# A change to a kernel

A Trainium2 kernel in raw Bass. Each change is traced through the code before it is run; then its result is given, and at the end why.

## The reference

~~~python
import numpy as np
import jax
import jax.numpy as jnp
def _softmax(x, axis=-1):
    return jax.nn.softmax(x, axis=axis)
def _gelu(x):
    return jax.nn.gelu(x, approximate=True)
def _silu(x):
    return jax.nn.silu(x)
def _sigmoid(x):
    return jax.nn.sigmoid(x)
def _layernorm(x, axis=-1, eps=1e-05):
    m = jnp.mean(x, axis=axis, keepdims=True)
    v = jnp.var(x, axis=axis, keepdims=True)
    return (x - m) / jnp.sqrt(v + eps)
def _scatter_add(tgt, idx, src, axis=0):
    return tgt.at[idx].add(src)
def _segment_sum(src, seg, n):
    return jax.ops.segment_sum(src, seg, n)
kernel_name = 'mk_prb_d1_jaxref_r4_0ad9c4'
def setup_inputs(seed: int=0):
    np.random.seed(seed)
    _w = jnp.asarray
    def _L0_attn_setup():
        import jax, jax.numpy as jnp
        import numpy as np
        NUM_HEADS = 16
        PHI = 1.6180339887
        STRIDE = 4
        LOCAL = 8
        def _strided_allowed(S):
            i = jnp.arange(S)[:, None]
            j = jnp.arange(S)[None, :]
            return (j % STRIDE == 0) | (jnp.abs(i - j) <= LOCAL)
        key = jax.random.key(seed)
        ks = jax.random.split(key, 6)
        B, S, H = (2, 512, 256)
        scale = H ** (-0.5)
        x = jax.random.normal(ks[0], (B, S, H), jnp.float32)
        q_w = jax.random.normal(ks[1], (H, H), jnp.float32) * scale
        k_w = jax.random.normal(ks[2], (H, H), jnp.float32) * scale
        v_w = jax.random.normal(ks[3], (H, H), jnp.float32) * scale
        o_w = jax.random.normal(ks[4], (H, H), jnp.float32) * scale
        o_b = jax.random.normal(ks[5], (H,), jnp.float32) * 0.01
        unity_scale = jnp.asarray(PHI, jnp.float32)
        return {'x': x, 'q_w': q_w, 'k_w': k_w, 'v_w': v_w, 'o_w': o_w, 'o_b': o_b, 'unity_scale': unity_scale}
    _L0_attn_in = _L0_attn_setup()
    def _L0_ffn_setup():
        import jax, jax.numpy as jnp
        import numpy as np
        FP8_MAX = 448.0
        key = jax.random.key(seed)
        k_x, k_w, k_b = jax.random.split(key, 3)
        B, S, IN, OUT = (4, 2048, 256, 256)
        x = jax.random.normal(k_x, (B, S, IN), dtype=jnp.float32)
        w_fp32 = jax.random.normal(k_w, (OUT, IN), dtype=jnp.float32)
        weight_fp8 = w_fp32.astype(jnp.float8_e4m3fn).astype(jnp.float32)
        bias = jax.random.normal(k_b, (OUT,), dtype=jnp.float32)
        input_scale = jnp.ones((1,), dtype=jnp.float32)
        weight_scale = jnp.ones((1,), dtype=jnp.float32)
        return {'x': x, 'weight_fp8': weight_fp8, 'bias': bias, 'input_scale': input_scale, 'weight_scale': weight_scale}
    _L0_ffn_in = _L0_ffn_setup()
    _d = {'L0_attn_x': _L0_attn_in['x'], 'L0_attn_q_w': _L0_attn_in['q_w'], 'L0_attn_k_w': _L0_attn_in['k_w'], 'L0_attn_v_w': _L0_attn_in['v_w'], 'L0_attn_o_w': _L0_attn_in['o_w'], 'L0_attn_o_b': _L0_attn_in['o_b'], 'L0_attn_unity_scale': _L0_attn_in['unity_scale'], 'L0_ffn_weight_fp8': _L0_ffn_in['weight_fp8'], 'L0_ffn_bias': _L0_ffn_in['bias'], 'L0_ffn_input_scale': _L0_ffn_in['input_scale'], 'L0_ffn_weight_scale': _L0_ffn_in['weight_scale']}
    _x0 = _d['L0_attn_x']
    _d['L0_attn_x'] = jax.random.normal(jax.random.fold_in(jax.random.key(seed), 1), (4, 2048, 256), dtype=_x0.dtype)
    del _x0
    return _d
def reference(L0_attn_x, L0_attn_q_w, L0_attn_k_w, L0_attn_v_w, L0_attn_o_w, L0_attn_o_b, L0_attn_unity_scale, L0_ffn_weight_fp8, L0_ffn_bias, L0_ffn_input_scale, L0_ffn_weight_scale):
    def _L0_attn_ref(x, q_w, k_w, v_w, o_w, o_b, unity_scale):
        import jax, jax.numpy as jnp
        import numpy as np
        NUM_HEADS = 16
        PHI = 1.6180339887
        STRIDE = 4
        LOCAL = 8
        def _strided_allowed(S):
            i = jnp.arange(S)[:, None]
            j = jnp.arange(S)[None, :]
            return (j % STRIDE == 0) | (jnp.abs(i - j) <= LOCAL)
        B, S, H = x.shape
        NH = NUM_HEADS
        D = H // NH
        q = (x @ q_w).reshape(B, S, NH, D).transpose(0, 2, 1, 3)
        k = (x @ k_w).reshape(B, S, NH, D).transpose(0, 2, 1, 3)
        v = (x @ v_w).reshape(B, S, NH, D).transpose(0, 2, 1, 3)
        q = q * jax.nn.sigmoid(unity_scale)
        scores = jnp.einsum('bhqd,bhkd->bhqk', q, k) / jnp.sqrt(jnp.asarray(D, x.dtype))
        allowed = _strided_allowed(S)
        scores = jnp.where(allowed, scores, -jnp.inf)
        attn = jax.nn.softmax(scores, axis=-1)
        out = jnp.einsum('bhqk,bhkd->bhqd', attn, v)
        out = out.transpose(0, 2, 1, 3).reshape(B, S, H)
        return out @ o_w + o_b
    def _L0_ffn_ref(x, weight_fp8, bias, input_scale, weight_scale):
        import jax, jax.numpy as jnp
        import numpy as np
        FP8_MAX = 448.0
        x_q = jnp.clip(x / input_scale, -FP8_MAX, FP8_MAX)
        x_dq = x_q.astype(jnp.float8_e4m3fn).astype(x.dtype) * input_scale
        w_dq = weight_fp8 * weight_scale
        out = jnp.einsum('bsi,oi->bso', x_dq, w_dq) + bias
        return out
    x = L0_attn_x
    xn = _layernorm(x, axis=-1)
    x = x + _L0_attn_ref(xn, L0_attn_q_w, L0_attn_k_w, L0_attn_v_w, L0_attn_o_w, L0_attn_o_b, L0_attn_unity_scale) + _L0_ffn_ref(xn, L0_ffn_weight_fp8, L0_ffn_bias, L0_ffn_input_scale, L0_ffn_weight_scale)
    return x
_drawn_inputs = setup_inputs
def setup_inputs(seed=0):
    import zlib
    import numpy as np
    out = dict(_drawn_inputs(seed))
    spreads = {}
    factors = {'L0_attn_q_w': 8.0,
     'L0_attn_k_w': 8.0,
     'L0_attn_v_w': 8.0,
     'L0_attn_o_w': 8.0,
     'L0_attn_o_b': 200.0,
     'L0_ffn_bias': 3.561}
    for name, (base, spread) in spreads.items():
        noise = np.random.default_rng([zlib.crc32(name.encode()), seed]).standard_normal(out[name].shape)
        drawn = base * np.exp(spread * noise) if base else spread * noise
        out[name] = jnp.asarray(drawn.astype(out[name].dtype))
    for name, factor in factors.items():
        out[name] = (out[name] * factor).astype(out[name].dtype)
    return out
~~~

## The kernel

This version passes the check below. Parts that the changes do not touch are left out, as marked.

~~~python
from contextlib import ExitStack
import concourse.bass as bass
from concourse import mybir
F32 = mybir.dt.float32
BF16 = mybir.dt.bfloat16
I32 = mybir.dt.int32
ALU = mybir.AluOpType
ACT = mybir.ActivationFunctionType
AX_X = mybir.AxisListType.X
B, S, H = 4, 2048, 256
NH, D = 16, 16
P = 128
KC = H // P
CH = 512
TT = CH // P
CPB = S // CH
G, HG = 4, 4
NIT = B * G
STEPS = NIT * CPB
STRIDE, LOCAL = 4, 8
NS = S // STRIDE
WIN = (P + 2 * LOCAL) // STRIDE * (STRIDE - 1)
WSTEP = P // STRIDE * (STRIDE - 1)
WPAD = LOCAL // STRIDE * (STRIDE - 1)
PARTS = 3
KR = 6 * D
KM = KR + PARTS
VW = 32
EPS = 1e-5
FP8_MAX = 448.0
FP8_MIN_NORMAL = 2.0 ** -6
# ... lines 32 to 37 stand in the diff
            return ctx.enter_context(nc.sbuf_tensor(name, shape, dt))
        def sem(name):
            return ctx.enter_context(nc.semaphore(name))
        ps = ctx.enter_context(nc.psum_tensor("ps_project", [P, 8, CH], F32))
        ps_q, ps_t, ps_k, ps_v = (ps[:, 2 * i:2 * i + 2, :] for i in range(4))
        ps_f = ps_t
        wq, wk, wv = (sb(n, [P, KC, H]) for n in ("wq", "wk", "wv"))
        w8 = sb("w8", [P, KC, H])
        w8_rest = sb("w8_rest", [P, KC, H])
        w8_parts = sb("w8_parts", [P, PARTS, KC, H], BF16)
# ... lines 48 to 54 stand in the diff
        mv = sb("mv", [P, TT, 2])
        var = sb("var", [P, TT])
        dev = sb("dev", [P, TT])
        newton = sb("newton", [P, 3, TT])
        rstd = sb("rstd", [P, TT])
        xn = sb("xn", [P, 2, TT, H])
# ... lines 61 to 72 stand in the diff
        v_set = sem("v_set")
        pads_stored = sem("pads_stored")
# ... lines 75 to 83 left out
        xnT_ready = sem("xnT_ready")
# ... lines 85 to 87 left out
        f_ready = sem("f_ready")
# ... lines 89 to 93 left out
        quant_chain = sem("quant_chain")
        power_ready = sem("power_ready")
        sum_ready = sem("sum_ready")
        y8_ready = sem("y8_ready")
        xb_ready = sem("xb_ready")
# ... lines 99 to 118 stand in the diff
            sp.dma_start(x_in[:, 0], x_rows[0]).then_inc(x_loaded[0], 16)
            sp.dma_start(scales[:, 0:1], io["input_scale"].partition_broadcast(P)).then_inc(c_loaded, 16)
            sp.dma_start(scales[:, 1:2], io["weight_scale"].partition_broadcast(P)).then_inc(c_loaded, 16)
            sp.dma_start(w8[:], io["w8T"].rearrange("(k p) f -> p k f", p=P)).then_inc(c_loaded, 16)
            sp.dma_start(bias[:], io["ffn_bias"].partition_broadcast(P)).then_inc(c_loaded, 16)
            sp.dma_start(bias_o[:], io["o_b"].partition_broadcast(P)).then_inc(c_loaded, 16)
# ... lines 125 to 136 stand in the diff
                    if n >= 0:
                        sp.wait_ge(xn_ready, c + 1)
                        sp.wait_ge(xb_ready, c + 1)
# ... lines 140 to 146 left out
                for w in range(2):
                    sp.wait_ge(lo_ready, 2 * c + w + 1)
                    for part in range(PARTS):
                        for side in range(2):
# ... lines 151 to 154 left out
                            for to, a, e in spans:
                                sp.dma_start(
                                    dram["qk"][w][bass.ds(b4 + side, 2, step=2), part, :, to:to + e - a]
                                    .rearrange("m r s -> r m s"),
                                    qk_parts[rows, k, w, part, :, a:e]).then_inc(qk_stored[k], 16)
                sp.wait_ge(v_copied, c + 1)
                for t in range(TT):
# ... lines 162 to 178 stand in the diff
            nc.gpsimd.memset(v_sb[:, 0, :, :, D:D + 1], 1.0).then_inc(v_set, 1)
            nc.gpsimd.memset(v_sb[:, 1, :, :, D:D + 1], 1.0).then_inc(v_set, 1)
            pool.wait_ge(bias_ready, 1)
            def body(j, n):
                c = CPB * j + n
                if isinstance(c, int) and c < 0:
# ... lines 185 to 193 stand in the diff
                pool.wait_ge(sum_ready, c + 1)
                if not (isinstance(c, int) and c < 2):
                    pool.wait_ge(f_ready, c - 1)
                nc.gpsimd.tensor_tensor(y8[:, k], quant[:], power[:], ALU.subtract).then_inc(y8_ready, 1)
            chunks(pool, body)
        @block.scalar
        def _(act):
            def body(j, n):
# ... lines 202 to 219 left out
                if main:
# ... lines 221 to 233 left out
                    nc.scalar.activation(qk_parts[:, k, 1, 1], rest[:, 1], ACT.Copy).then_inc(mid_ready, 1)
            chunks(act, body)
# ... lines 236 to 243 stand in the diff
            nc.vector.tensor_scalar(w8[:], w8[:], scales[:, 1:2], scales[:, 0:1], ALU.mult, ALU.mult).then_inc(setup, 1)
            dve.wait_ge(setup, 1)
            nc.vector.tensor_copy(w8_parts[:, 0], w8[:]).then_inc(setup, 1)
            dve.wait_ge(setup, 2)
            nc.vector.tensor_tensor(w8_rest[:], w8[:], w8_parts[:, 0], ALU.subtract).then_inc(setup, 1)
            dve.wait_ge(setup, 3)
# ... lines 250 to 255 stand in the diff
                main = not (isinstance(c, int) and c < 0)
                ahead = not (isinstance(c, int) and c + 1 > B * CPB - 1)
                done = 6 * (c + 1)
                if ahead:
                    dve.wait_ge(x_loaded[k1], 16 * (half(j, n + 1) + 1))
                    for t in range(TT):
                        last = nc.vector.bn_stats(stats[:, t], x_in[:, k1, t])
# ... lines 263 to 265 left out
                    for t in range(TT):
                        last = nc.vector.bn_aggr(mv[:, t], stats[:, t])
# ... lines 268 to 287 stand in the diff
                    dve.wait_ge(stat, done + 3)
                    nc.vector.tensor_tensor(newton[:, 1], newton[:, 0], newton[:, 0], ALU.mult).then_inc(stat, 1)
# ... lines 290 to 294 left out
                    nc.vector.tensor_tensor(rstd[:], newton[:, 1], newton[:, 0], ALU.mult).then_inc(setup, 1)
                    dve.wait_ge(setup, c + 6)
                    for t in range(TT):
# ... lines 298 to 303 stand in the diff
                        nc.vector.tensor_tensor(rest[:, w], src, qk_parts[:, k, w, 0],
                                                ALU.subtract).then_inc(rest_ready, 1)
                    for w in range(2):
# ... lines 307 to 320 stand in the diff
            def body(j, n):
                c = CPB * j + n
                k, k1 = n % 2, (n + 1) % 2
                main = not (isinstance(c, int) and c < 0)
# ... lines 325 to 380 left out
ROUNDS = NS // P + 1
SU = ROUNDS * HG
# ... lines 383 to 394 left out
def part_attend(nc, dram, keep):
    before = {FIRST: 0}
# ... lines 397 to 401 left out
        def at(self, d=0):
            return 2 * CPB * self.j + self.n + d
        def exists(self, d=0):
            return not isinstance(self.at(d), int) or 0 <= self.at(d) < STEPS
        def queries(self, d=0):
            return (self.n + d) % CPB
        def iteration(self, d=0):
            return 2 * self.j + (self.n + d) // CPB
        def parity(self, d=0):
            return (self.n + d) // CPB % 2
        def half_iteration(self, d=0):
            return self.j + (self.n + d) // CPB // 2
        def half(self, d=0):
            return CPB * self.j + (self.n + d) // 2
# ... lines 416 to 428 left out
    def steps(eng, body):
        for n in range(FIRST, 2):
            body(Step(0, n))
        with eng.Fori(0, (STEPS - 8) // 8) as j:
            for n in range(2, 10):
                body(Step(j, n))
        for n in range(STEPS - 6, LAST + 1):
            body(Step(0, n))
    with ExitStack() as ctx:
        def sb(name, shape, dt=F32):
            return ctx.enter_context(nc.sbuf_tensor(name, shape, dt))
        def sem(name):
            return ctx.enter_context(nc.semaphore(name))
        ps = ctx.enter_context(nc.psum_tensor("ps_attend", [P, 8, CH], F32))
# ... lines 443 to 450 stand in the diff
        peak = sb("peak", [P, 2, HG, TT])
        top = sb("top", [P, HG, TT])
# ... lines 453 to 456 left out
        attn = sb("attn", [P, 2, TT * HG, D])
        scale = sb("scale", [P, 2])
# ... lines 459 to 468 stand in the diff
        u_used = sem("u_used")
        top_chain = sem("top_chain")
# ... lines 471 to 479 left out
        def _(pool):
            for par in range(2):
                nc.gpsimd.memset(k_op[par][:, HG * S:], 0.0).then_inc(tails_set, 1)
                pool.wait_ge(tails_set, par + 1)
# ... lines 484 to 489 stand in the diff
                if ("negmax",) in st.units():
                    par, cols = st.n % 2, slice(st.queries(1) * CH, (st.queries(1) + 1) * CH)
                    sp.wait_ge(u_used, st.unit_named(0, ("negmax",)))
                    if st.n >= 1:
                        sp.wait_ge(negmax_loaded, 16 * st.at(0))
                    sp.dma_start(dram["negmax"][par].rearrange("k (t q) -> (k t) q", q=P),
                                   negmax_rows[0:HG * PARTS * TT, par]).then_inc(negmax_stored, 16)
                    sp.wait_ge(negmax_stored, 16 * st.at(2))
                    sp.dma_start(
                        q_op[st.parity(1)][KR:KM, :].rearrange("p (h s) -> p h s", h=HG)[:, :, cols],
                        dram["negmax"][par].rearrange("(h a) s -> a h s", a=PARTS)).then_inc(negmax_loaded, 16)
                if ("out",) in st.units():
                    sp.wait_ge(u_used, st.unit_named(0, ("out",)))
                    rows = slice(st.queries(-1) * CH, (st.queries(-1) + 1) * CH)
                    sp.dma_start(
                        dram["attn"][st.iteration(-1), rows, :].rearrange("(t p) w -> p t w", p=P),
                        attn[:, (st.n - 1) % 2].rearrange("p (t h) d -> p t (h d)", t=TT)).then_inc(attn_stored[(st.n - 1) % 2], 16)
            steps(sp, body)
            for k in range(2):
# ... lines 509 to 533 stand in the diff
                act.wait_ge(pv_done, ROUNDS * st.at())
                if st.n >= 3:
                    act.wait_ge(u_ready, st.unit_named(-2, ("out",)))
                nc.scalar.activation(out_rows[:, (st.n - 1) % 2], ps_o[(st.n - 1) % 2], ACT.Copy).then_inc(out_copied, 1)
            def body(st):
                for r in range(ROUNDS):
                    for h in range(HG):
                        if st.exists():
                            i = r * HG + h
                            act.wait_ge(s_ready, SU * st.at() + i + 1)
                            if h == 0 and st.n >= 1:
                                act.wait_ge(pv_done, ROUNDS * st.at(-1) + r + 1)
# ... lines 546 to 555 stand in the diff
            dve.wait_ge(scale_ready, 1)
            nc.vector.tensor_scalar(scale[:, 1:2], scale[:, 0:1], 0.5 * D ** -0.5, 0.5 * D ** -0.5, ALU.mult,
                                    ALU.add).then_inc(scale_ready, 1)
            def body(st):
                units = st.units()
                for i, unit in enumerate(units):
                    src = ps_v[i % 3]
# ... lines 563 to 603 left out
        def _(pe):
            def score(st, r, h):
# ... lines 606 to 613 left out
                elif st.n >= 1:
                    pe.wait_ge(exp_done, SU * st.at(-1) + {0: 19, 1: 20, 2: 18}[i])
                if r < ROUNDS - 1:
# ... lines 617 to 629 stand in the diff
                free = st.bank_free(i)
                if free is not None:
                    pe.wait_ge(u_used, free)
                if kind == "max":
                    q, k = q_op[st.parity(2)], k_op[st.parity(2)]
                    t, h = m // HG, m % HG
                    q0 = h * S + st.queries(2) * CH
# ... lines 637 to 643 left out
                        nc.tensor.matmul(bank[:, 0:TT * WIN], keep["ident_bf"][:], keep["max_mask"][:, mask],
                                         start=True, stop=False)
# ... lines 646 to 652 left out
                    ins = nc.tensor.matmul(bank[0:HG * PARTS * TT, 0:P], parts, keep["ident_bf"][:],
                                           start=True, stop=True)
# ... lines 655 to 660 left out
            def weigh(st, d, r):
# ... lines 662 to 667 left out
                if r < ROUNDS - 1:
                    pe.wait_ge(exp_done, SU * st.at(d) + (r + 1) * HG)
                    for h in range(HG):
# ... lines 671 to 677 stand in the diff
                            ins = nc.tensor.matmul(out[h * VW:(h + 1) * VW, t * P:(t + 1) * P],
                                                   v[0:WIN, tile, h * VW:(h + 1) * VW],
                                                   probs[0:WIN, r, h, t * P:(t + 1) * P],
                                                   start=False, stop=(t == TT - 1))
                ins.then_inc(pv_done, 1)
            def body(st):
                units = list(enumerate(st.units()))
                def next_unit():
                    i, u = units.pop(0)
                    unit(st, i, u[0], u[-1])
                for r in range(ROUNDS):
                    while units and units[0][1][0] != "max" and (
                            r >= (M_AT if units[0][1][0] == "negmax" else T_AT)):
                        next_unit()
                    for h in range(HG):
                        if st.exists():
                            score(st, r, h)
                        if units and units[0][1][0] == "max":
                            next_unit()
                    if r >= 2 and st.exists():
                        weigh(st, 0, r - 2)
                    if r < 2 and st.exists(-1):
                        weigh(st, -1, r + 3)
            pe.wait_ge(tails_set, 2)
            steps(pe, body)
def part_finish(nc, io, dram, keep, out):
    with ExitStack() as ctx:
        def sb(name, shape, dt=F32):
            return ctx.enter_context(nc.sbuf_tensor(name, shape, dt))
        def sem(name):
            return ctx.enter_context(nc.semaphore(name))
        ps = ctx.enter_context(nc.psum_tensor("ps_finish", [P, 8, CH], F32))
        ps_t = [ps[:, 2 * i:2 * i + 2] for i in range(2)]
# ... lines 711 to 765 stand in the diff
                        last = nc.tensor.matmul(ps_y[k][:, t // 2, t % 2 * H:(t % 2 + 1) * H],
                                                heads_T[:, k, i, t * P:(t + 1) * P], keep["wo"][:, i],
                                                start=(i == 0), stop=(i == KC - 1))
                last.then_inc(y_ready, 1)
            chunks(pe, body)
        @block.scalar
# ... lines 772 to 803 stand in the diff
    with ExitStack() as ctx:
        def sb(name, shape, dt=F32):
            return ctx.enter_context(nc.sbuf_tensor(name, shape, dt))
# ... lines 807 to 816 stand in the diff
        part_project(nc, io, dram, keep)
        part_attend(nc, dram, keep)
        part_finish(nc, io, dram, keep, out)
def kernel(L0_attn_x, L0_attn_q_w, L0_attn_k_w, L0_attn_v_w, L0_attn_o_w, L0_attn_o_b, L0_attn_unity_scale,
# ... lines 821 to 826 left out
    rel = STRIDE * (key // 3) + 1 + key % 3 - LOCAL
    near = np.abs(rel[:, None] - q[None, :]) <= LOCAL
# ... lines 829 to 835 stand in the diff
        return np.ascontiguousarray(w.transpose(0, 1, 2, 4, 3)).reshape(H, H)
    arrays = {
# ... lines 838 to 845 left out
        "ffn_bias": np.asarray(L0_ffn_bias),
        "input_scale": np.asarray(L0_ffn_input_scale),
# ... lines 848 to 854 stand in the diff
          for n, a in arrays.items()}
    out = nc.dram_tensor("out", [B, S, H], F32, kind="ExternalOutput").ap()
# ... lines 857 to 859 left out
~~~

## The check

Each version is built for the chip and then run in the instruction-level simulator with its race detector on. The run must end, and the outputs must be finite and agree with the reference within bounds. A version can fail by a data race, a semaphore race, a deadlock, NaN or inf, wrong values, a read of memory that it has not written, or a refusal by the build. The simulator fills memory that was never written with NaN and refuses most reads of bytes that still belong to an earlier tile. The race detector takes semaphore waits and drains, with what follows from them, as order. Queue order serves between TensorE's matmuls and transposes, except in the row-tile case below; on another engine it does not order a compute instruction's write after an earlier compute instruction's read, whatever the distance. It also counts as data races, when nothing orders them, two engines on one PSUM bank and 32-partition quadrant, reads included; two matmuls from different row tiles of one tiling mode into one bank and quadrant; and two Pool instructions in which different Q7 cores both read or both write the same 16 partitions, the cores being counted from each operand's start partition. A wait on an engine's compute instruction covers its earlier compute instructions. Most reads of SBUF or PSUM bytes last written under another tensor's name are refused, padding included.

## Change 1, to the kernel above

~~~diff
--- before.py
+++ after.py
@@ -32,6 +32,26 @@
 ROUND = 1.5 * 2.0 ** 20
 BIG = 1e30
 MASKS = 3
+def chunks(eng, body):
+    for n in range(-1, 3):
+        body(0, n)
+    with eng.Fori(0, B - 2) as j:
+        for n in range(3, 3 + CPB):
+            body(j, n)
+    for n in range(B * CPB - CPB - 1, B * CPB):
+        body(0, n)
+def load_qk(eng, dram, operands, it, par):
+    q, k = dram["qk"]
+    def rows(t, a, b):
+        return t[it, a:b].rearrange("a (r h) s -> (a r) (h s)", h=HG)
+    for op, cols, parts in (
+            ("k_op", (0, 3), rows(k, 0, 3)),
+            ("k_op", (3, 5), rows(k, 0, 2)),
+            ("k_op", (5, 6), rows(k, 0, 1)),
+            ("q_op", (0, 3), rows(q, 0, 1).partition_broadcast(3)),
+            ("q_op", (3, 5), rows(q, 1, 2).partition_broadcast(2)),
+            ("q_op", (5, 6), rows(q, 2, 3))):
+        eng.dma_start(operands[op][cols[0] * D:cols[1] * D, 0:HG * S], parts).then_inc(operands["qk_loaded"][par], 16)
 def part_project(nc, io, dram, keep):
     with ExitStack() as ctx:
         def sb(name, shape, dt=F32):
@@ -48,7 +68,6 @@
         bias = sb("bias", [P, H])
         bias_o = sb("bias_o", [P, H])
         scales = sb("scales", [P, 3])
-        zeros = sb("zeros", [NIT, LOCAL * HG * VW])
         x_in = sb("x_in", [P, 2, TT, H])
         stats = sb("stats", [P, TT, 6])
         counts = sb("counts", [P, TT])
@@ -61,12 +80,13 @@
         xnT = sb("xnT", [P, 2, KC, CH])
         qk_parts = sb("qk_parts", [P, 2, 2, PARTS, KC, CH], BF16)
         rest = sb("rest", [P, 2, KC, CH])
+        max_mask_f = rest[:].rearrange("p w i n -> p (w i n)")[:, 0:MASKS * TT * WIN].rearrange(
+            "p (m n) -> p m n", m=MASKS)
         v_sb = sb("v_sb", [P, 2, TT, NH, VW])
         quant = sb("quant", [P, KC, CH])
+        zeros = quant[0:NIT].rearrange("p i n -> p (i n)")[:, 0:LOCAL * HG * VW]
         power = sb("power", [P, KC, CH])
         y8 = sb("y8", [P, 2, KC, CH], BF16)
-        xb = sb("xb", [P, TT, H])
-        base = sb("base", [P, 2, TT, H])
         w_loaded = sem("w_loaded")
         c_loaded = sem("c_loaded")
         zeros_set = sem("zeros_set")
@@ -99,20 +119,11 @@
         base_ready = sem("base_ready")
         qk_stored = [sem(f"qk_stored{i}") for i in range(2)]
         v_stored = [sem(f"v_stored{i}") for i in range(2)]
-        base_stored = [sem(f"base_stored{i}") for i in range(2)]
         x_rows = io["x"].rearrange("b (c t p) f -> (b c) p t f", t=TT, p=P)
-        base_rows = dram["base"].rearrange("(c t p) f -> c p t f", t=TT, p=P)
+        base = keep["base"].rearrange("p (c t) f -> p c (t f)", t=TT)
         block = ctx.enter_context(nc.Block())
         def half(j, n):
             return CPB // 2 * j + n // 2
-        def chunks(eng, body):
-            for n in range(-1, 3):
-                body(0, n)
-            with eng.Fori(0, B - 2) as j:
-                for n in range(3, 3 + CPB):
-                    body(j, n)
-            for n in range(B * CPB - CPB - 1, B * CPB):
-                body(0, n)
         @block.sync
         def _(sp):
             sp.dma_start(keep["ident"][:], io["ident"]).then_inc(c_loaded, 16)
@@ -125,12 +136,12 @@
             for w, name in ((wq, "q_w"), (wk, "k_w"), (wv, "v_w")):
                 sp.dma_start(w[:], io[name].rearrange("(k p) f -> p k f", p=P)).then_inc(w_loaded, 16)
             sp.dma_start(keep["unity"][:], io["unity"].partition_broadcast(P)).then_inc(c_loaded, 16)
-            sp.dma_start(keep["max_mask_f"][:], io["max_mask"].rearrange("m p n -> p m n")).then_inc(c_loaded, 16)
-            sp.dma_start(keep["key_mask_f"][0:WIN], io["key_mask"].rearrange("m p n -> p m n")).then_inc(c_loaded, 16)
+            sp.dma_start(max_mask_f, io["max_mask"].rearrange("m p n -> p m n")).then_inc(c_loaded, 16)
+            sp.dma_start(keep["key_seen"][0:WIN], io["key_seen"].rearrange("m p n -> p m n")).then_inc(c_loaded, 16)
             sp.dma_start(keep["wo"][:], io["o_w"].rearrange("(k p) f -> p k f", p=P)).then_inc(c_loaded, 16)
             sp.wait_ge(zeros_set, 1)
             for edge in (0, LOCAL + S):
-                sp.dma_start(dram["v"][:, edge:edge + LOCAL, :], zeros[:]).then_inc(pads_stored, 16)
+                sp.dma_start(dram["v"][:, edge:edge + LOCAL, :].rearrange("i t w -> i (t w)"), zeros).then_inc(pads_stored, 16)
             def body(j, n):
                 c = CPB * j + n
                 if n >= -1 and not (isinstance(c, int) and c + 2 > B * CPB - 1):
@@ -162,17 +173,18 @@
                     row = LOCAL + cq * CH + t * P
                     sp.dma_start(dram["v"][bass.ds(b4, G), row:row + P, :].rearrange("g p w -> p g w"),
                                  v_sb[:, k, t].rearrange("p (g h) w -> p g (h w)", g=G)).then_inc(v_stored[k], 16)
-                sp.wait_ge(base_ready, c + 1)
-                sp.dma_start(base_rows[c], base[:, k]).then_inc(base_stored[k], 16)
+                if isinstance(c, int) and c == B * CPB - 2:
+                    for par in range(2):
+                        sp.wait_ge(qk_stored[par], 16 * 18 * (half(j, n) + 1 - par))
+                    load_qk(sp, dram, keep, 0, 0)
             chunks(sp, body)
             sp.wait_ge(pads_stored, 32)
             for k in range(2):
                 sp.wait_ge(qk_stored[k], 16 * 18 * B * CPB // 2)
                 sp.wait_ge(v_stored[k], 16 * TT * B * CPB // 2)
-                sp.wait_ge(base_stored[k], 16 * B * CPB // 2)
         @block.gpsimd
         def _(pool):
-            nc.gpsimd.memset(zeros[:], 0.0).then_inc(zeros_set, 1)
+            nc.gpsimd.memset(zeros, 0.0).then_inc(zeros_set, 1)
             nc.gpsimd.memset(v_sb[:, 0, :, :, D:VW], 0.0).then_inc(v_set, 1)
             nc.gpsimd.memset(v_sb[:, 1, :, :, D:VW], 0.0).then_inc(v_set, 1)
             pool.wait_ge(v_set, 2)
@@ -185,9 +197,8 @@
                     return
                 k = n % 2
                 pool.wait_ge(x_loaded[k], 16 * (half(j, n) + 1))
-                if not (isinstance(c, int) and c < 1):
-                    pool.wait_ge(base_ready, c)
-                nc.gpsimd.tensor_tensor(xb[:], x_in[:, k], bias[:].unsqueeze(1).broadcast_to([P, TT, H]),
+                nc.gpsimd.tensor_tensor(base[:, c].rearrange("p (t f) -> p t f", t=TT), x_in[:, k],
+                                        bias[:].unsqueeze(1).broadcast_to([P, TT, H]),
                                         ALU.add).then_inc(xb_ready, 1)
                 pool.wait_ge(power_ready, c + 1)
                 nc.gpsimd.tensor_tensor(quant[:], quant[:], power[:], ALU.add).then_inc(sum_ready, 1)
@@ -236,8 +247,7 @@
         @block.vector
         def _(dve):
             dve.wait_ge(c_loaded, 16 * 10)
-            nc.vector.tensor_copy(keep["max_mask"][:], keep["max_mask_f"][:])
-            nc.vector.tensor_copy(keep["key_mask"][0:WIN], keep["key_mask_f"][0:WIN])
+            nc.vector.tensor_copy(keep["max_mask"][:], max_mask_f)
             nc.vector.tensor_copy(keep["ident_bf"][:], keep["ident"][:])
             nc.vector.reciprocal(scales[:, 2:3], scales[:, 0:1])
             nc.vector.tensor_tensor(bias[:], bias[:], bias_o[:], ALU.add).then_inc(bias_ready, 1)
@@ -250,6 +260,11 @@
             nc.vector.tensor_copy(w8_parts[:, 1], w8_rest[:]).then_inc(setup, 1)
             dve.wait_ge(setup, 4)
             nc.vector.tensor_tensor(w8_parts[:, 2], w8_rest[:], w8_parts[:, 1], ALU.subtract).then_inc(w8_ready, 1)
+            def add_linear(c):
+                dve.wait_ge(f_ready, c + 1)
+                dve.wait_ge(xb_ready, c + 1)
+                nc.vector.tensor_tensor(base[:, c], ps_f.rearrange("p a f -> p (a f)"), base[:, c],
+                                        ALU.add).then_inc(base_ready, 1)
             def body(j, n):
                 c = CPB * j + n
                 k, k1 = n % 2, (n + 1) % 2
@@ -268,20 +283,6 @@
                     last.then_inc(stat, 1)
                     dve.wait_ge(stat, done + 2)
                     nc.vector.tensor_scalar(var[:], mv[:, :, 1], EPS, None, ALU.add).then_inc(var_ready, 1)
-                if main:
-                    dve.wait_ge(xnT_ready, c + 1)
-                    if not (isinstance(c, int) and c < 1):
-                        dve.wait_ge(y8_ready, c)
-                    nc.vector.tensor_scalar(quant[:], xnT[:, k], scales[:, 2:3], FP8_MAX, ALU.mult,
-                                            ALU.min).then_inc(quant_chain, 1)
-                    dve.wait_ge(quant_chain, 3 * c + 1)
-                    nc.vector.tensor_scalar(quant[:], quant[:], -FP8_MAX, None, ALU.max).then_inc(quant_chain, 1)
-                    dve.wait_ge(quant_chain, 3 * c + 2)
-                    nc.vector.tensor_scalar(power[:].bitcast(I32), quant[:].bitcast(I32), 0x7F800000, None,
-                                            ALU.bitwise_and).then_inc(quant_chain, 1)
-                    dve.wait_ge(quant_chain, 3 * c + 3)
-                    nc.vector.tensor_scalar(power[:], power[:], FP8_MIN_NORMAL, ROUND, ALU.max,
-                                            ALU.mult).then_inc(power_ready, 1)
                 if ahead:
                     dve.wait_ge(dev_ready, c + 2)
                     nc.vector.reciprocal(newton[:, 0], dev[:]).then_inc(stat, 1)
@@ -298,6 +299,24 @@
                         last = nc.vector.tensor_scalar(xn[:, k1, t], x_in[:, k1, t], mv[:, t, 0:1],
                                                        rstd[:, t:t + 1], ALU.subtract, ALU.mult)
                     last.then_inc(xn_ready, 1)
+                if not (isinstance(c, int) and c < 1):
+                    add_linear(c - 1)
+                if main:
+                    dve.wait_ge(xnT_ready, c + 1)
+                    if isinstance(c, int) and c == 0:
+                        dve.wait_ge(pads_stored, 32)
+                    if not (isinstance(c, int) and c < 1):
+                        dve.wait_ge(y8_ready, c)
+                    nc.vector.tensor_scalar(quant[:], xnT[:, k], scales[:, 2:3], FP8_MAX, ALU.mult,
+                                            ALU.min).then_inc(quant_chain, 1)
+                    dve.wait_ge(quant_chain, 3 * c + 1)
+                    nc.vector.tensor_scalar(quant[:], quant[:], -FP8_MAX, None, ALU.max).then_inc(quant_chain, 1)
+                    dve.wait_ge(quant_chain, 3 * c + 2)
+                    nc.vector.tensor_scalar(power[:].bitcast(I32), quant[:].bitcast(I32), 0x7F800000, None,
+                                            ALU.bitwise_and).then_inc(quant_chain, 1)
+                    dve.wait_ge(quant_chain, 3 * c + 3)
+                    nc.vector.tensor_scalar(power[:], power[:], FP8_MIN_NORMAL, ROUND, ALU.max,
+                                            ALU.mult).then_inc(power_ready, 1)
                 if main:
                     for w, src in ((0, ps_q), (1, ps_k)):
                         dve.wait_ge(hi_ready, 2 * c + w + 1)
@@ -307,14 +326,8 @@
                         dve.wait_ge(mid_ready, 2 * c + w + 1)
                         nc.vector.tensor_tensor(qk_parts[:, k, w, 2], rest[:, w], qk_parts[:, k, w, 1],
                                                 ALU.subtract).then_inc(lo_ready, 1)
-                    dve.wait_ge(f_ready, c + 1)
-                    dve.wait_ge(xb_ready, c + 1)
-                    if not (isinstance(c, int) and c < 2):
-                        dve.wait_ge(base_stored[k], 16 * half(j, n))
-                    nc.vector.tensor_tensor(base[:, k].rearrange("p t f -> p (t f)"),
-                                            ps_f.rearrange("p a f -> p (a f)"),
-                                            xb[:].rearrange("p t f -> p (t f)"), ALU.add).then_inc(base_ready, 1)
             chunks(dve, body)
+            add_linear(B * CPB - 1)
         @block.tensor
         def _(pe):
             pe.wait_ge(c_loaded, 16 * 10)
@@ -443,8 +456,8 @@
         ps_s = [ps[:, i] for i in range(3)]
         ps_v = [ps[:, 3 + i] for i in range(3)]
         ps_o = [ps[:, 6 + i] for i in range(2)]
-        q_op = [sb(f"q_op{i}", [P, HG * S], BF16) for i in range(2)]
-        k_op = [sb(f"k_op{i}", [P, HG * S + 2 * WPAD], BF16) for i in range(2)]
+        q_op = [keep["q_op"], sb("q_op1", [P, HG * S], BF16)]
+        k_op = [keep["k_op"], sb("k_op1", [P, HG * S + 2 * WPAD], BF16)]
         v_op = [sb(f"v_op{i}", [P, NS // P + S // P, HG * VW]) for i in range(2)]
         probs = sb("probs", [P, ROUNDS, HG, CH])
         out_rows = sb("out_rows", [P, 2, CH])
@@ -459,10 +472,11 @@
         tails_set = sem("tails_set")
         ones_set = sem("ones_set")
         scale_ready = sem("scale_ready")
-        qk_loaded = [sem(f"qk_loaded{i}") for i in range(2)]
+        qk_loaded = keep["qk_loaded"]
         v_loaded = [sem(f"v_loaded{i}") for i in range(2)]
         s_ready = sem("s_ready")
         exp_done = sem("exp_done")
+        seen_done = sem("seen_done")
         pv_done = sem("pv_done")
         out_copied = sem("out_copied")
         u_ready = sem("u_ready")
@@ -484,6 +498,14 @@
             for par in range(2):
                 nc.gpsimd.memset(k_op[par][KR:KM, 0:HG * S], 1.0).then_inc(ones_set, 1)
                 pool.wait_ge(ones_set, par + 1)
+            def body(st):
+                mask = {0: 0, CPB - 1: 2}.get(st.queries(), 1)
+                for h in range(HG if st.exists() else 0):
+                    pool.wait_ge(exp_done, SU * st.at(1) - HG + h + 1)
+                    window_probs = probs[0:WIN, ROUNDS - 1, h].bitcast(I32)
+                    nc.gpsimd.tensor_tensor(window_probs, window_probs, keep["key_seen"][0:WIN, mask],
+                                            ALU.mult).then_inc(seen_done, 1)
+            steps(pool, body)
         @block.sync
         def _(sp):
             def body(st):
@@ -509,25 +531,16 @@
                 sp.wait_ge(attn_stored[k], 16 * STEPS // 2)
         @block.scalar
         def _(act):
-            def load(it, par):
-                q, k, v = dram["qk"][0], dram["qk"][1], dram["v"]
-                def rows(t, a, b):
-                    return t[it, a:b].rearrange("a (r h) s -> (a r) (h s)", h=HG)
-                act.dma_start(k_op[par][0:3 * D, 0:HG * S], rows(k, 0, 3)).then_inc(qk_loaded[par], 16)
-                act.dma_start(k_op[par][3 * D:5 * D, 0:HG * S], rows(k, 0, 2)).then_inc(qk_loaded[par], 16)
-                act.dma_start(k_op[par][5 * D:6 * D, 0:HG * S], rows(k, 0, 1)).then_inc(qk_loaded[par], 16)
-                act.dma_start(q_op[par][0:3 * D, :], rows(q, 0, 1).partition_broadcast(3)).then_inc(qk_loaded[par], 16)
-                act.dma_start(q_op[par][3 * D:5 * D, :], rows(q, 1, 2).partition_broadcast(2)).then_inc(qk_loaded[par], 16)
-                act.dma_start(q_op[par][5 * D:6 * D, :], rows(q, 2, 3)).then_inc(qk_loaded[par], 16)
+            def load_v(it, par):
+                v = dram["v"][it]
                 act.dma_start(v_op[par][:, 0:NS // P, :],
-                             v[it, LOCAL:LOCAL + S, :].rearrange("(c p r) w -> r p c w", p=P, r=STRIDE)[0]
-                             ).then_inc(v_loaded[par], 16)
+                              v[LOCAL:LOCAL + S, :].rearrange("(c p r) w -> r p c w", p=P, r=STRIDE)[0]
+                              ).then_inc(v_loaded[par], 16)
                 for r in range(STRIDE - 1):
-                    one = v[it]
-                    src = bass.AP(tensor=one.tensor, offset=one.offset + (1 + r) * HG * VW,
+                    src = bass.AP(tensor=v.tensor, offset=v.offset + (1 + r) * HG * VW,
                                   ap=[[STRIDE * HG * VW, WIN // 3], [P * HG * VW, S // P], [1, HG * VW]])
                     act.dma_start(v_op[par][r:WIN:STRIDE - 1, NS // P:, :], src).then_inc(v_loaded[par], 16)
-            load(0, 0)
+            load_v(0, 0)
             nc.scalar.activation(scale[:, 0:1], keep["unity"][:], ACT.Tanh, scale=0.5).then_inc(scale_ready, 1)
             act.wait_ge(scale_ready, 2)
             def copy_out(st):
@@ -546,10 +559,14 @@
                             rows = P if r < ROUNDS - 1 else WIN
                             nc.scalar.activation(probs[0:rows, r, h], ps_s[i % 3][0:rows], ACT.Exp,
                                                  scale=scale[0:rows, 1:2]).then_inc(exp_done, 1)
+                        if r == 0 and h == 0 and st.queries() == 0 and st.exists() and st.exists(4):
+                            par = st.parity(4)
+                            load_qk(act, dram, {"q_op": q_op[par], "k_op": k_op[par], "qk_loaded": qk_loaded},
+                                    st.iteration(4), par)
                         if r == 2 and h == 1 and st.exists(-1):
                             copy_out(st)
                         if r == 2 and h == 1 and st.queries() == 0 and st.exists() and st.exists(4):
-                            load(st.iteration(4), st.parity(4))
+                            load_v(st.iteration(4), st.parity(4))
             steps(act, body)
         @block.vector
         def _(dve):
@@ -617,13 +634,10 @@
                     ins = nc.tensor.matmul(ps_s[i % 3], k[0:KM, h * S + r * P:h * S + (r + 1) * P],
                                            q[0:KM, q0:q0 + CH], start=True, stop=True)
                 else:
-                    mask = {0: 0, CPB - 1: 2}.get(st.queries(), 1)
-                    nc.tensor.matmul(ps_s[i % 3][0:WIN], keep["ident_bf"][0:WIN, 0:WIN], keep["key_mask"][0:WIN, mask],
-                                     start=True, stop=False)
                     for t in range(TT):
                         at = h * S + window(st.queries() * TT + t)
                         ins = nc.tensor.matmul(ps_s[i % 3][0:WIN, t * P:(t + 1) * P], k[0:KM, at:at + WIN],
-                                               q[0:KM, q0 + t * P:q0 + (t + 1) * P], start=False, stop=(t == TT - 1))
+                                               q[0:KM, q0 + t * P:q0 + (t + 1) * P], start=True, stop=True)
                 ins.then_inc(s_ready, 1)
             def unit(st, i, kind, m):
                 bank = ps_v[i % 3]
@@ -671,7 +685,7 @@
                         ins = nc.tensor.matmul(out[h * VW:(h + 1) * VW], v[:, r, h * VW:(h + 1) * VW], probs[:, r, h],
                                                start=(r == 0), stop=False)
                 else:
-                    pe.wait_ge(exp_done, SU * st.at(d + 1))
+                    pe.wait_ge(seen_done, HG * st.at(d + 1))
                     for t in range(TT):
                         tile = NS // P + st.queries(d) * TT + t
                         for h in range(HG):
@@ -711,55 +725,47 @@
         ps_y = [ps[:, 4 + 2 * i:6 + 2 * i] for i in range(2)]
         heads = sb("heads", [P, 2, TT, H])
         heads_T = sb("heads_T", [P, 2, KC, CH])
-        base = sb("base_in", [P, 2, TT, H])
-        total = sb("total", [P, 2, TT, H])
         heads_loaded = [sem(f"heads_loaded{i}") for i in range(2)]
-        base_loaded = [sem(f"base_loaded{i}") for i in range(2)]
         turned = sem("turned")
         copied = sem("copied")
         y_ready = sem("y_ready")
         total_ready = sem("total_ready")
-        out_stored = [sem(f"out_stored{i}") for i in range(2)]
-        base_rows = dram["base"].rearrange("(c t p) f -> c p t f", t=TT, p=P)
+        out_stored = sem("out_stored")
+        base = keep["base"].rearrange("p (c t) f -> p c (t f)", t=TT)
         out_rows = out.rearrange("b (c t p) f -> (b c) p t f", t=TT, p=P)
         block = ctx.enter_context(nc.Block())
-        def chunks(eng, body):
-            for n in range(CPB):
-                body(0, n)
-            with eng.Fori(1, B) as j:
-                for n in range(CPB):
-                    body(j, n)
         @block.sync
         def _(sp):
             def body(j, n):
-                c, k = CPB * j + n, n % 2
-                early = isinstance(c, int) and c < 2
-                if not early:
+                c = CPB * j + n + 1
+                if isinstance(c, int) and c > B * CPB - 1:
+                    return
+                k = (n + 1) % 2
+                if not (isinstance(c, int) and c < 2):
                     sp.wait_ge(turned, c - 1)
                 for t in range(TT):
-                    row = n * CH + t * P
+                    row = (n + 1) % CPB * CH + t * P
                     sp.dma_start(heads[:, k, t].rearrange("p (g w) -> p g w", g=G),
-                                 dram["attn"][bass.ds(j * G, G), row:row + P, :].rearrange("g p w -> p g w")
-                                 ).then_inc(heads_loaded[k], 16)
-                if not early:
-                    sp.wait_ge(total_ready, c - 1)
-                sp.dma_start(base[:, k], base_rows[c]).then_inc(base_loaded[k], 16)
+                                 dram["attn"][bass.ds((j + (n + 1) // CPB) * G, G), row:row + P, :]
+                                 .rearrange("g p w -> p g w")).then_inc(heads_loaded[k], 16)
             chunks(sp, body)
         @block.tensor
         def _(pe):
             def body(j, n):
-                c, k = CPB * j + n, n % 2
-                early = isinstance(c, int) and c < 2
-                pe.wait_ge(heads_loaded[k], 16 * TT * (CPB // 2 * j + n // 2 + 1))
-                if not early:
-                    pe.wait_ge(copied, c - 1)
-                for i in range(KC):
-                    for t in range(TT):
-                        last = nc.tensor.transpose(ps_t[k][:, i, t * P:(t + 1) * P],
-                                                   heads[:, k, t, i * P:(i + 1) * P], keep["ident"][:])
-                last.then_inc(turned, 1)
+                c, k, k1 = CPB * j + n, n % 2, (n + 1) % 2
+                if not (isinstance(c, int) and c + 1 > B * CPB - 1):
+                    pe.wait_ge(heads_loaded[k1], 16 * TT * (CPB // 2 * j + (n + 1) // 2 + 1))
+                    if not (isinstance(c, int) and c < 1):
+                        pe.wait_ge(copied, c)
+                    for i in range(KC):
+                        for t in range(TT):
+                            last = nc.tensor.transpose(ps_t[k1][:, i, t * P:(t + 1) * P],
+                                                       heads[:, k1, t, i * P:(i + 1) * P], keep["ident"][:])
+                    last.then_inc(turned, 1)
+                if isinstance(c, int) and c < 0:
+                    return
                 pe.wait_ge(copied, c + 1)
-                if not early:
+                if not (isinstance(c, int) and c < 2):
                     pe.wait_ge(total_ready, c - 1)
                 for t in range(TT):
                     for i in range(KC):
@@ -772,32 +778,36 @@
         def _(act):
             def body(j, n):
                 c, k = CPB * j + n, n % 2
-                act.wait_ge(turned, c + 1)
-                if not (isinstance(c, int) and c < 2):
-                    act.wait_ge(y_ready, c - 1)
-                nc.scalar.activation(heads_T[:, k], ps_t[k], ACT.Copy).then_inc(copied, 1)
-                act.wait_ge(total_ready, c + 1)
-                act.dma_start(out_rows[c], total[:, k]).then_inc(out_stored[k], 16)
+                c1, k1 = c + 1, (n + 1) % 2
+                if not (isinstance(c, int) and c1 > B * CPB - 1):
+                    act.wait_ge(turned, c1 + 1)
+                    if not (isinstance(c, int) and c1 < 2):
+                        act.wait_ge(y_ready, c1 - 1)
+                    nc.scalar.activation(heads_T[:, k1], ps_t[k1], ACT.Copy).then_inc(copied, 1)
+                if isinstance(c, int) and c < 1:
+                    return
+                act.wait_ge(total_ready, c)
+                act.dma_start(out_rows[c - 1], keep["base"].rearrange("p (c t) f -> p c t f", t=TT)[:, c - 1]
+                              ).then_inc(out_stored, 16)
             chunks(act, body)
-            for k in range(2):
-                act.wait_ge(out_stored[k], 16 * B * CPB // 2)
+            n = B * CPB
+            act.wait_ge(total_ready, n)
+            act.dma_start(out_rows[n - 1], keep["base"][:, (n - 1) * TT:n * TT]).then_inc(out_stored, 16)
+            act.wait_ge(out_stored, 16 * n)
         @block.vector
         def _(dve):
             def body(j, n):
                 c, k = CPB * j + n, n % 2
+                if isinstance(c, int) and c < 0:
+                    return
                 dve.wait_ge(y_ready, c + 1)
-                dve.wait_ge(base_loaded[k], 16 * (CPB // 2 * j + n // 2 + 1))
-                if not (isinstance(c, int) and c < 2):
-                    dve.wait_ge(out_stored[k], 16 * (CPB // 2 * j + n // 2))
-                nc.vector.tensor_tensor(total[:, k].rearrange("p t f -> p (t f)"),
-                                        ps_y[k].rearrange("p a f -> p (a f)"),
-                                        base[:, k].rearrange("p t f -> p (t f)"), ALU.add).then_inc(total_ready, 1)
+                nc.vector.tensor_tensor(base[:, c], ps_y[k].rearrange("p a f -> p (a f)"), base[:, c],
+                                        ALU.add).then_inc(total_ready, 1)
             chunks(dve, body)
 def build(nc, io, out):
     dram = {
         "qk": [nc.dram_tensor(f"{n}_parts_dram", [NIT, PARTS, HG * D, S], BF16).ap() for n in "qk"],
         "v": nc.dram_tensor("v_dram", [NIT, LOCAL + S + LOCAL, HG * VW], F32).ap(),
-        "base": nc.dram_tensor("base_dram", [B * S, H], F32).ap(),
         "attn": nc.dram_tensor("attn_dram", [NIT, S, HG * D], F32).ap(),
         "negmax": nc.dram_tensor("negmax_dram", [2, HG * PARTS, CH], BF16).ap(),
     }
@@ -807,10 +817,12 @@
         keep = {
             "ident": sb("ident", [P, P]),
             "ident_bf": sb("ident_bf", [P, P], BF16),
-            "max_mask_f": sb("max_mask_f", [P, MASKS, TT * WIN]),
             "max_mask": sb("max_mask", [P, MASKS, TT * WIN], BF16),
-            "key_mask_f": sb("key_mask_f", [P, MASKS, CH]),
-            "key_mask": sb("key_mask", [P, MASKS, CH], BF16),
+            "key_seen": sb("key_seen", [P, MASKS, CH], I32),
+            "base": sb("base", [P, B * S // P, H]),
+            "q_op": sb("q_op0", [P, HG * S], BF16),
+            "k_op": sb("k_op0", [P, HG * S + 2 * WPAD], BF16),
+            "qk_loaded": [ctx.enter_context(nc.semaphore(f"qk_loaded{i}")) for i in range(2)],
             "wo": sb("wo", [P, KC, H]),
             "unity": sb("unity", [P, 1]),
         }
@@ -829,7 +841,7 @@
     seen = np.stack([np.stack([near] * TT, 1)] * MASKS)
     seen[0, :, 0] &= (rel >= 0)[:, None]
     seen[MASKS - 1, :, TT - 1] &= (rel < P)[:, None]
-    key_mask = np.where(seen, np.float32(0), np.float32(-BIG)).reshape(MASKS, WIN, CH)
+    key_seen = seen.reshape(MASKS, WIN, CH).astype(np.int32)
     max_mask = np.where(seen.transpose(0, 3, 2, 1), np.float32(0), np.float32(-BIG)).reshape(MASKS, P, TT * WIN)
     def columns(w):
         w = np.asarray(w).reshape(H, KC, G // KC, HG, D)
@@ -848,7 +860,7 @@
         "weight_scale": np.asarray(L0_ffn_weight_scale),
         "ident": np.eye(P, dtype=np.float32),
         "max_mask": np.ascontiguousarray(max_mask),
-        "key_mask": np.ascontiguousarray(key_mask),
+        "key_seen": key_seen,
     }
     nc = bacc.Bacc("TRN2", target_bir_lowering=False, num_devices=1)
     io = {n: nc.dram_tensor(f"in_{n}", a.shape, mybir.dt.from_np(a.dtype), kind="ExternalInput").ap()
~~~

### Trace

1. The diff, hunk by hunk.
   - `chunks` and `load_qk` become module functions.
   - `zeros` becomes a view of `quant`, and `max_mask_f` a view of `rest`. `xb` and the staged `base` go; `base` is a view of `keep["base"]`.
   - SP: mask loads, pad stores, `load_qk` at chunk 14, no base stores. Pool writes `base[:, c]`.
   - DVE: `add_linear` runs one chunk late; the quantising block moves after the `xn` block.
   - Attend: slot 0 of `q_op` and `k_op`, and all of `qk_loaded`, come from `keep`. Pool multiplies the window `probs` by `key_seen`; the PE drops the mask matmul and waits `seen_done`. Act splits `load`.
   - Finish: one-chunk skew, adding in place in `base`. Build and inputs: new tensors, `key_seen` int32.

2. Space, in bytes per partition.
   - Keep: 512 + 256 + 2592 + 6144 + 65536 + 16384 + 16408 + 2048 + 4 = 109884.
   - Project: weights 13312, biases 2048, `scales` and the small statistics 252, `x_in` 8192, `xn` 8192, `xnT` 8192, `qk_parts` 24576, `rest` 8192, `v_sb` 16384, `quant` 4096, `power` 4096, `y8` 4096, giving 101628.
   - Together 211512, against about 208 KiB by the Trainium skill's SBUF page. About 1,300 bytes remain, enough for padding of the small tensors.
   - Attend's visible part: 109884 + 32792 + 20480 + 40960 + 4096 + 2048 + about 200 = 210460. Four allocation lines are left out, so this total cannot be formed; about 2.5 KiB remains for them. Project fits, attend probably.

3. Are the aliased views safe? `zeros` is 16 partitions by 8·4·32 = 1024 floats, exactly `quant`'s row. Pool memsets it, SP waits `zeros_set`, and both stores raise `pads_stored` to 32. DVE's first write of `quant` is at c = 0, behind `dve.wait_ge(pads_stored, 32)`. `max_mask_f` needs 3·432 = 1296 of 2048 floats. Its DVE read precedes the `setup` increments that DVE waits on before body writes `rest`, so the later write is ordered. The names are unchanged since both are views. `c_loaded` still totals ten DMAs.

4. Does the late `add_linear` race or stall? Pool writes `base[:, c]` once per chunk and raises `xb_ready`; DVE waits `f_ready` and `xb_ready` at c + 1. Calls run for chunks 0 to 14 inside bodies 1 to 15, with 15 after the loop, so `base_ready` reaches 16. Removing Pool's `base_ready` wait is harmless because no slot is reused. Only one input is PSUM, which the skill's PSUM page allows.

5. Could DVE now wait on itself through Act? In body c DVE waits `dev_ready` c + 2 before `add_linear(c - 1)`. A cycle needs Act to issue the `xnT` copy of chunk c before the root for c + 1, with that copy behind PE transposes needing `base_ready` c. Act lines 202 to 219 and the PE lines are left out; nothing printed shows that order. With the root first, chunk c + 1's statistics need only `x_loaded`, which SP supplies after `xn_ready` and `xb_ready` of an earlier chunk, so the chain moves. `xnT` reuse: if its refill follows transposes held by `base_ready`, it follows the earlier quantising read. This remains open only on unseen lines.

6. The early load. At c = 14 `half` is 7: waits are 16·18·8 for slot 0 (chunks 0, 2, …, 14) and 16·18·7 for slot 1 (1, …, 13), all stores issued so far. `load_qk(..., 0, 0)` then reads iteration 0, written by chunks 0 to 3; chunk 15 writes iterations 12 to 15. Six DMAs raise `qk_loaded[0]` by 96, as the removed `load(0, 0)` did. The DMA may still run in attend: Pool's memsets touch the column tail and rows 96:99, while the load touches rows 0:96 and columns 0:8192. Disjoint.

7. Act's later loads moved from r = 2 to r = 0, h = 0. At step 4 the target is slot 0, last read by scores of step 3. Act has just waited `s_ready` ≥ 20·4 + 1, an increment behind all of step 3's score matmuls. Max units of that iteration ran two steps earlier. The negmax DMA writes rows 96:99 only. At step 0 slot 1 is fresh; step 56 loads iteration 15, and step 60 fails `exists(4)`. `load_v` stays at the old place.

8. The window multiply. For step s Pool waits `exp_done` 20(s + 1) − 4 + h + 1, which is round 4's head h: 17 to 20 at s = 0. PE waits `seen_done` 4(s + 1) before weighing round 4. Act's next write of that round waits for `pv_done` of the round, hence for Pool too. Both operands are [108, 512] in SBUF, four bytes wide, so Pool may touch them. All operands of the multiply start at partition 0, so no Q7 core pair conflicts among the multiplies, and heads occupy disjoint columns. `key_seen` was loaded before DVE's `c_loaded` wait in project.

9. Values. Masked keys are no longer lowered before `Exp`, so a disallowed key far above the allowed maximum can give inf. With `q_w` and `k_w` eight times larger, scores have spread near 53, so an excess of 88 is rare but can occur. Multiplying the bit pattern as int32 by 0 gives 0, not NaN. The kept pattern times 1: the skill's GPSIMD page says the ordinary path computes in fp32, so patterns below 2^30 could round by at most 32 units, about 2^-18 relative. That is small. The matmul reads rows 0:108 only, all multiplied. An inf survives briefly in SBUF; whether a transient inf is itself refused is not stated for that buffer.

10. The four `start=True` matmuls in one bank clear bits, not data, by the PSUM page; each column block has a single matmul, so earlier blocks survive.

11. Finish. SP chunks 0 to 15 come from n = −1 to 14; `turned` c − 1 frees slot c − 2. PE transposes c + 1 after `copied` ≥ c, then multiplies c after `copied` c + 1 and `total_ready` c − 1. Act copies c + 1 after `y_ready` c, stores c − 1 after `total_ready` c, and 15 at the end: 16 stores, final wait 256. Each wait points to an earlier body, so no cycle. `base` chunks are never reused.

12. Weighing. No printed line gives a certain fault. The riskiest access is the in-place int32 multiply of `probs`, closed by `exp_done`, `seen_done` and `pv_done`; next come transient inf, the tight space and the unseen Act order. The forecast is that the version passes.

Verdict before the run: it passes the check (chance of passing: 73 in 100).

### Result

The version produced NaN or inf.

~~~text
NonfiniteError: dt.float32@ps_attend_set+512:[[4096, 108], [1, 512]]_acted has 1 nonfinite elements, 0.0018084490740740739%
~~~

## Trying a fix

Step 9 found it. `+512` is bank 1, `ps_s[1]`; `[4096, 108]` is `WIN` rows, so the window `Exp` overflowed once in 55296. Masking must precede `Exp`; `max_mask` against `ident_bf` supplies it without restoring `key_mask`.

~~~diff
--- before.py
+++ after.py
@@ -635,8 +635,12 @@
                                            q[0:KM, q0:q0 + CH], start=True, stop=True)
                 else:
+                    mask = {0: 0, CPB - 1: 2}.get(st.queries(), 1)
                     for t in range(TT):
                         at = h * S + window(st.queries() * TT + t)
+                        nc.tensor.matmul(ps_s[i % 3][0:WIN, t * P:(t + 1) * P],
+                                         keep["max_mask"][:, mask, t * WIN:(t + 1) * WIN],
+                                         keep["ident_bf"][:], start=True, stop=False)
                         ins = nc.tensor.matmul(ps_s[i % 3][0:WIN, t * P:(t + 1) * P], k[0:KM, at:at + WIN],
-                                               q[0:KM, q0 + t * P:q0 + (t + 1) * P], start=True, stop=True)
+                                               q[0:KM, q0 + t * P:q0 + (t + 1) * P], start=False, stop=True)
                 ins.then_inc(s_ready, 1)
             def unit(st, i, kind, m):
~~~

Each 128-column block first receives the transpose of its `max_mask` slice, zero or about -1e30, then its scores, so disallowed entries give `Exp` zero. Clearing the bank's bits at the next block leaves finished data. No table, bytes or semaphore is added, and both operands were written in project. Pool's multiply stays, so its integer arithmetic remains untested; it looks sound, which favours a pass. Chance of passing: 86 in 100.

The patched version passed the check.

The pass confirms that the window `Exp` no longer overflows and that the rest of change 1 holds in the simulator; the patched version was not run on a chip. The patch cures the fault and adds four mask matmuls per window score. Pool's multiply remains, though masked `probs` are already 0. "Masking must precede `Exp`" is too strong: bounding the exponent there would also prevent the infinity.

## Why change 1 failed

The rule comes from the code's arithmetic: a maximum bounds only the keys it was taken over. The one subtracted through the negmax rows is taken under `max_mask`, over allowed keys, so a disallowed score may exceed it by more than about 88.7, where fp32 `Exp` overflows. The removed `keep["key_mask"]` matmul put -1e30 under such keys and protected them.

On a chip (not run) `key_seen` holds 0 at that element, and a bit pattern read as int32 times 0 is 0, with or without the fp32 conversion the Trainium skill's GPSIMD page describes. So only the checker objects to this infinity.

The trace in hindsight. Step 9 found the cause and then let it go: "an excess of 88 is rare but can occur", and "whether a transient inf is itself refused is not stated". Both were left unchecked. The check lists "NaN or inf" among the faults without limiting it to the outputs.

The rarity needed a count. There are 4 · 16 · 2048 = 131072 query rows, each with about 95 disallowed window keys, some 12.5 million chances. With a spread near 53 the allowed maximum lies about 3 spreads up, so 88.7 more means about 4.7 spreads, near one in a million: several overflows are expected on a rough normal estimate, and rows with a large q raise it. The factors of 8.0 on `q_w` and `k_w` are printed.

Step 12 then ranked the multiply's ordering above this. In step 11, "Each wait points to an earlier body" is not so: PE body c waits for `heads_loaded` raised by SP body c, and Act body c waits for `turned` raised by PE body c. Its conclusion that there is no cycle stands. The patched version keeps the aliased views, the early load, the multiply and the finishing part, and it passed with all of them.

To carry over. When a change moves a mask from before `Exp` to after it, check whether the subtracted maximum still covers the masked keys, and multiply the overflow chance by the number of masked scores, since this check also refuses an intermediate infinity.
